# A change to a kernel

A Trainium2 kernel in raw Bass. Each change is traced through the code before it is run; then its result is given, and at the end why.

## The inputs

The reference program's inputs, by name, type and shape:

~~~text
L0_attn_x: float32 [2, 2048, 256]
L0_attn_w_attn: float32 [256, 768]
L0_attn_w_proj: float32 [256, 256]
L0_attn_lambda_q1: float32 [8]
L0_attn_lambda_q2: float32 [8]
L0_attn_lambda_k1: float32 [8]
L0_attn_lambda_k2: float32 [8]
L0_attn_gamma: float32 [16]
L0_ffn_gate_w: float32 [8, 256]
L0_ffn_beta: float32 [8]
L0_ffn_gate_proj_w: float32 [8, 256, 512]
L0_ffn_up_proj_w: float32 [8, 256, 512]
L0_ffn_down_proj_w: float32 [8, 512, 256]
L0_ffn_shared_gate_w: float32 [1, 256, 512]
L0_ffn_shared_up_w: float32 [1, 256, 512]
L0_ffn_shared_down_w: float32 [1, 512, 256]
L1_attn_in_proj_w: float32 [1024, 256]
L1_attn_conv_w: float32 [512, 1, 4]
L1_attn_conv_b: float32 [512]
L1_attn_x_proj_w: float32 [48, 512]
L1_attn_dt_proj_w: float32 [512, 16]
L1_attn_dt_proj_b: float32 [512]
L1_attn_A_log: float32 [512, 16]
L1_attn_D_skip: float32 [512]
L1_attn_out_proj_w: float32 [256, 512]
L1_ffn_k0: bool [512, 1024]
L1_ffn_k1: bool [1024, 1024]
L1_ffn_k2: bool [1024, 256]
L1_ffn_s0: float32 []
L1_ffn_s1: float32 []
L1_ffn_s2: float32 []
~~~

## The kernel

This version passes the check below. Parts that the changes do not touch are left out, as marked.

~~~python
import numpy as np
import concourse.bass as bass
from concourse import mybir
from contextlib import ExitStack
F32 = mybir.dt.float32
BF16 = mybir.dt.bfloat16
F16 = mybir.dt.float16
U32 = mybir.dt.uint32
U8 = mybir.dt.uint8
ACT = mybir.ActivationFunctionType
ALU = mybir.AluOpType
AX = mybir.AxisListType
# ... lines 13 to 50 left out
        self.eng, self.sem, self.per, self.n, self.base = eng, sem, per_turn, 0, 0
    def turn(self, base):
        self.base, self.n = base, 0
# ... lines 54 to 63 left out
def phase_norm_qkv(nc, io, keep, dram):
    with ExitStack() as ctx:
# ... lines 66 to 84 left out
        region = sb("region", [P, E])
        before = sb("before", [P, P])
# ... lines 87 to 238 left out
        def _(dve):
# ... lines 240 to 297 left out
            def place_rows(n):
                dve.wait_ge(ranked, n + 1 + CREDIT)
                c.after(dve.tensor_tensor(place[:], psK, region[:].unsqueeze(1).to_broadcast([P, TPB, E]), ALU.add))
# ... lines 301 to 323 left out
            def tables():
                dve.wait_ge(ranked, NBLK + 1 + CREDIT)
                c.after(dve.tensor_copy(count[:], psK[:, 0]))
                c.mark(dve.tensor_tensor(tail_f[:], count[:], region[:], ALU.add))
# ... lines 328 to 338 left out
                c.after(dve.scalar_tensor_tensor(out=shift[:], in0=starts[:], scalar=-float(P), in1=region[:],
# ... lines 340 to 363 left out
            c.mark(dve.tensor_scalar(region[:], iota_e, float(REG), None, ALU.mult))
# ... lines 365 to 540 left out
def phase_experts(nc, io, keep, dram):
    with ExitStack() as ctx:
# ... lines 543 to 566 left out
        def steps(eng, step, first, last):
            lo, hi = 4, RT - 2
            for i in range(first, lo):
                step(i, i % 2)
            with eng.Fori(0, (hi - lo) // 2) as j:
                for s in range(2):
                    step(2 * j + lo + s, s)
            for i in range(hi, last + 1):
                step(i, i % 2)
# ... lines 576 to 582 left out
        def _(sp):
# ... lines 584 to 594 left out
            def step(i, s):
# ... lines 596 to 599 left out
            steps(sp, step, -1, RT + 3)
# ... lines 601 to 603 left out
        def _(act):
            def step(i, s):
# ... lines 606 to 616 left out
            steps(act, step, 0, RT)
        @block.vector
        def _(dve):
            def step(i, s):
                if known(i + 1, 0):
                    dve.wait_ge(x_turned, i + 2 + CREDIT)
                    if known(i + 1, 2):
                        dve.wait_ge(gu_done, i + CREDIT)
                    dve.tensor_copy(xT[:, 1 - s], psX[:]).then_inc(xT_ready, 1)
                if known(i, 0):
                    dve.wait_ge(sg_ready, i + 1 + CREDIT)
                    if known(i, 2):
                        dve.wait_ge(h_turned, i - 1 + CREDIT)
                    dve.tensor_tensor(h[:, s], sg[:, s], psU[:, s], ALU.mult).then_inc(h_ready, 1)
                if known(i - 2, 0):
                    dve.wait_ge(d_done, i - 1 + CREDIT)
                    if known(i - 2, 2):
                        dve.wait_ge(y_out[s], 16 * half(i - 2, s) + CREDIT)
                    dve.tensor_copy(y[:, s], psY[:]).then_inc(y_ready, 1)
            steps(dve, step, -1, RT + 1)
        @block.tensor
        def _(pe):
            pe.wait_ge(keep["moe_w"], 16 * 3 * E)
            def turn_x(i, s):
                pe.wait_ge(x_in[s], 16 * half(i, s) + 16 + CREDIT)
                if known(i, 1):
                    pe.wait_ge(xT_ready, i + CREDIT)
                for k in range(KD):
                    ins = pe.transpose(psX[:, k], x[:, s, k * P:(k + 1) * P], keep["ident"][:])
                ins.then_inc(x_turned, 1)
            def step(i, s):
                if known(i, 0):
                    e = pe.value_load(at(keep["table"][0:1, 0], i), min_val=0, max_val=E - 1)
                    pe.wait_ge(xT_ready, i + 1 + CREDIT)
                    if known(i, 2):
                        pe.wait_ge(h_ready, i - 1 + CREDIT)
                    for w, dst in ((keep["wg"], psG), (keep["wu"], psU)):
                        for k in range(KD):
                            ins = pe.matmul(dst[:, s], xT[:, s, k], w[:, bass.ds(e, 1), k].rearrange("p o m -> p (o m)"),
                                            start=(k == 0), stop=(k == KD - 1))
                    ins.then_inc(gu_done, 1)
                if known(i + 1, 0):
                    turn_x(i + 1, 1 - s)
                if known(i - 2, 0):
                    e = pe.value_load(at(keep["table"][0:1, 0], i - 2), min_val=0, max_val=E - 1)
                    pe.wait_ge(hT_ready, i - 1 + CREDIT)
                    if known(i - 2, 1):
                        pe.wait_ge(y_ready, i - 2 + CREDIT)
                    for m in range(MT):
                        ins = pe.matmul(psY[:], hT[:, s, m], keep["wd"][:, bass.ds(e, 1), m].rearrange("p o d -> p (o d)"),
                                        start=(m == 0), stop=(m == MT - 1))
                    ins.then_inc(d_done, 1)
                if known(i - 1, 0):
                    pe.wait_ge(h_ready, i + CREDIT)
                    if known(i - 1, 2):
                        pe.wait_ge(hT_ready, i - 2 + CREDIT)
                    for m in range(MT):
                        ins = pe.transpose(psH[:, 1 - s, m], h[:, 1 - s, m * P:(m + 1) * P], keep["ident"][:])
                    ins.then_inc(h_turned, 1)
            steps(pe, step, -1, RT + 1)
def score_steps():
    out = []
    for c in range(BPB):
        for st in range(TPB * c + TPB):
            r = st - TPB * c
            first = c == 0 and st == 1
            out.append((c, st, 0 if r < 0 or first else P * r, first))
    return out
def max_items():
    diag = [tuple((i, i // TPB, P * (n + 1)) for i in range(n, ST_T, TPB)) for n in range(TPB)]
    masked = [diag[0], diag[1][:2], diag[1][2:]] + [(one,) for group in diag[2:] for one in group]
    full = [((i, ch, BLK),) for i in range(ST_T) for ch in range(i // TPB)]
    order = sorted([((n + 0.5) / len(part), part is full, n) for part in (masked, full) for n in range(len(part))])
    return [(a, (full if plain else masked)[n], not plain) for at, plain, n in order for a in range(2)]
def phase_attention(nc, io, keep, dram):
    with ExitStack() as ctx:
        sb = lambda name, shape, dt=F32: ctx.enter_context(nc.sbuf_tensor(name, shape, dt))
        ps = lambda name, shape, dt=F32: ctx.enter_context(nc.psum_tensor(name, shape, dt))
        sems = []
        sem = lambda name: credited(ctx, nc, sems, name)
# ... lines 697 to 703 stand in the diff
        FOLD = LAG + 3
        POST = FOLD + 3
        TURN = 2
        AHEAD = 0.26
        END = TOTAL + POST + 1
        LAST = [max(k for k, s in enumerate(STEPS) if s[0] == c) for c in range(BPB)]
        DIAG = [k for k, (c, st, off, first) in enumerate(STEPS) if st >= TPB * c]
        MIX = 3
        GATHER, MIX_AT = TPB * 3 + 1, TPB * 6 + 1
        HALF = P // 2
        KM = 6 * HD
        KS = KM + 3
        NEXT = TPB * BPB + 1
        kslab = [sb(f"kslab{u}", [P, T], BF16) for u in range(RING)]
        qslab = [sb(f"qslab{u}", [P, T], BF16) for u in range(RING)]
        vaug = [sb(f"vaug{u}", [P, ST_T, VW]) for u in range(2)]
        prob = [sb(f"prob{s}", [P, 2, BLK]) for s in range(BUFS)]
        pmax = sb("pmax", [P, 2, ST_T, BPB])
        nmax = sb("nmax", [P, 2 * ST_T])
        mT = sb("mT", [2 * ST_T, P])
        mrest = sb("mrest", [2 * ST_T, 2, P])
        mpart = sb("mpart", [2 * ST_T, 3, P], BF16)
        ident_b = sb("ident_b", [P, 2, P], BF16)
        mask_q = sb("mask_q", [P, 2, P], BF16)
        fold = sb("fold", [P, 2, OC])
        ov = [sb(f"ov{s}", [P, BLK]) for s in range(2)]
        o = sb("o_head", [P, 2, ST_T, 2, OC])
        rs = sb("rs", [P, ST_T, 2])
        rl = sb("rl", [P, ST_T])
        o1 = sb("o1", [P, ST_T, VD])
        o2 = sb("o2", [P, ST_T, VD])
        mix_x = [sb(f"mix_x{s}", [P, D]) for s in range(MIX)]
        mix_f = [sb(f"mix_f{s}", [P, D]) for s in range(MIX)]
        routed = [sb(f"routed{s}", [P, 2, D]) for s in range(2)]
        mix_w = sb("mix_w", [P, 2, D])
        mix_s = sb("mix_s", [P, D])
        lam_in = sb("lam_in", [P, 4, HD])
        lam_w = sb("lam_w", [P, 2, HD])
        lam_s = sb("lam_s", [P, 2])
        lam_e = sb("lam_e", [P, 2])
        lam = sb("lam", [P, 2])
        psS = [ps(f"psS{s}", [P, 2, BLK]) for s in range(2)]
        psR = [ps(f"psR{s}", [P, BLK]) for s in range(BANKS)]
        psV = ps("psVo", [P, BLK])
        lam_load = sem("b_lam_load")
        lam_step = sem("b_lam_step")
        lam_exp = sem("b_lam_exp")
        lam_ready = sem("b_lam_ready")
        masks = sem("b_masks")
        ones_ready = sem("b_ones_ready")
        setup = sem("b_setup")
        slab_in = [sem(f"b_slab_in{u}") for u in range(RING)]
        mrow_in = sem("b_mrow_in")
        scores_done = sem("b_scores_done")
        prob_ready = sem("b_prob_ready")
        prob_masked = sem("b_prob_masked")
        pv_done = sem("b_pv_done")
        ov_ready = sem("b_ov_ready")
        ring_full = sem("b_ring_full")
        ring_free = [sem(f"b_ring_free{s}") for s in range(BANKS)]
        nmax_ready = sem("b_nmax_ready")
        mchain = sem("b_mchain")
        mpart_ready = sem("b_mpart_ready")
        rs_chain = sem("b_rs_chain")
        rs_ready = sem("b_rs_ready")
        pchain = sem("b_pchain")
        v_ready = sem("b_v_ready")
        post_done = sem("b_post_done")
        mix_in = [sem(f"b_mix_in{s}") for s in range(MIX)]
        gathered = [ctx.enter_context(nc.semaphore(f"b_gathered{s}")) for s in range(2)]
        mix_step = sem("b_mix_step")
        mix_out = sem("b_mix_out")
        block = ctx.enter_context(nc.Block())
        q_rows = dram["q"].rearrange("b n x d t -> (b n) x d t")
        k_rows = dram["k"].rearrange("b n x d t -> (b n) x d t")
        v_rows = keep["v"][:].rearrange("p b h s d -> p (b h) s d")
        o_rows = keep["o"]
        def place_items():
            spans = [2 * (BLK - off) + 110 for c, st, off, first in STEPS]
            costs = [sum(w for i, ch, w in parts) + 100 for a, parts, masked in ITEMS]
            late, early, done = [[] for _ in STEPS], [[] for _ in STEPS], 0
            for x, cost in enumerate(costs):
                at = (done + cost / 2) / sum(costs) - AHEAD
                done += cost
                k, where = 0, (at if at >= 0 else at + 1) * sum(spans)
                while sum(spans[:k + 1]) < where:
                    k += 1
                (late if at >= 0 else early)[k].append(x)
            return late, early
        LATE, EARLY = place_items()
        K_TURN = max(k for k in range(NSTEP) if LATE[k]) + TURN
        assert K_TURN < NSTEP - TURN
        START = [("max", 0, x) for x in range(NITEM)] + [("turn", 0, 0)]
        START += [("max", 1, x) for k in range(NSTEP) for x in EARLY[k]]
        def fills_at(g):
            n, k = g // NSTEP, g % NSTEP
            got = []
            if n + 1 < NH:
                got += [("max", n + 1, x) for x in LATE[k]]
            if n + 2 < NH:
                got += [("max", n + 2, x) for x in EARLY[k]]
            if n + 1 < NH and k == K_TURN:
                got.append(("turn", n + 1, 0))
            for m in (n - 1, n):
                for c in range(BPB):
                    if 0 <= m < NH and NSTEP * m + LAST[c] + FOLD == g:
                        got.append(("fold", m, c))
            return got
        FILLS = [fills_at(g) for g in range(END)]
        PLACE = {fill: at for at, fill in enumerate(START + [x for fills in FILLS for x in fills])}
# ... lines 814 to 822 stand in the diff
        @block.sync
        def _(sp):
            for s in sems:
                sp.sem_inc(s, CREDIT)
            for w, name in enumerate(("lq1", "lk1", "lq2", "lk2")):
                sp.dma_start(lam_in[:, w, :], io[name].partition_broadcast(P)).then_inc(lam_load, 16)
            sp.wait_ge(ones_ready, 2 * RING + CREDIT)
            def load(n):
                u = n % RING
                if n >= RING:
                    sp.wait_ge(scores_done, NSTEP * (n - RING + 1) + CREDIT)
                for a in range(2):
                    row, lo = 2 * n + a, HALF * a
                    sp.dma_start(qslab[u][lo:lo + 3 * HD, :], q_rows[row, 0].unsqueeze(0).to_broadcast([3, HD, T]))\
                      .then_inc(slab_in[u], 16)
                    sp.dma_start(qslab[u][lo + 3 * HD:lo + 5 * HD, :], q_rows[row, 1].unsqueeze(0).to_broadcast([2, HD, T]))\
                      .then_inc(slab_in[u], 16)
                    sp.dma_start(qslab[u][lo + 5 * HD:lo + 6 * HD, :], q_rows[row, 2]).then_inc(slab_in[u], 16)
                    for at, count in ((0, 3), (3, 2), (5, 1)):
                        sp.dma_start(kslab[u][lo + at * HD:lo + (at + count) * HD, :],
                                     k_rows[row, 0:count].rearrange("x d t -> (x d) t")).then_inc(slab_in[u], 16)
            def maxima(n):
                sp.wait_ge(mpart_ready, n + 1 + CREDIT)
                for a in range(2):
                    for x in range(3):
                        row = HALF * a + KM + x
                        sp.dma_start(qslab[n % RING][row:row + 1, :].rearrange("o (i t) -> o i t", t=P),
                                     mpart[a * ST_T:(a + 1) * ST_T, x, :]).then_inc(mrow_in, 16)
            tile_rows = lambda t, n: t[n * P:(n + 1) * P, :]
            def mix_load(n):
                if n >= MIX:
                    sp.wait_ge(mix_step, 4 * (n - MIX + 1) + CREDIT)
                sp.dma_start(mix_x[n % MIX][:], tile_rows(io["x"], n)).then_inc(mix_in[n % MIX], 16)
                sp.dma_start(mix_f[n % MIX][:], tile_rows(dram["y"], n)).then_inc(mix_in[n % MIX], 16)
            def mix_store(n):
                sp.wait_ge(mix_step, 4 * (n + 1) + CREDIT)
                sp.dma_start(tile_rows(dram["xf"], n), mix_x[n % MIX][:]).then_inc(mix_out, 16)
                sp.wait_ge(mix_out, 16 * n + 16 + CREDIT)
            load(0)
            load(1)
            maxima(0)
            mix_load(0)
            mix_load(1)
            for n in range(2, NH):
                load(n)
                maxima(n - 1)
                if n > 2:
                    mix_store(n - 3)
                mix_load(n)
            maxima(NH - 1)
            for n in range(NH - 3, NH):
                mix_store(n)
        @block.gpsimd
        def _(pool):
            c = Chain(pool, masks)
            for u in range(RING):
                for a in range(2):
                    pool.memset(kslab[u][HALF * a + 32:HALF * a + HALF, :], 1.0).then_inc(ones_ready, 1)
            pool.wait_ge(ones_ready, 2 * RING + CREDIT)
            c.mark(pool.memset(ident_b[:], 0.0))
            c.mark(pool.memset(mask_q[:], 0.0))
            c.mark(pool.memset(fold[:], 0.0))
            c.wait()
            for a in range(2):
                rows = slice(HALF * a, HALF * a + HALF)
                for part in range(2):
                    c.mark(pool.affine_select(out=ident_b[rows, part], in_=ident_b[rows, part], compare_op=ALU.not_equal,
                                              fill=1.0, base=HALF * part, pattern=[[-1, P]], channel_multiplier=1))
                    c.mark(pool.affine_select(out=mask_q[rows, part], in_=mask_q[rows, part], compare_op=ALU.is_ge,
                                              fill=NEG, base=HALF * part, pattern=[[-1, P]], channel_multiplier=1))
            c.wait()
            for odd in range(2):
                c.after(pool.affine_select(out=fold[:], in_=fold[:], compare_op=ALU.not_equal, fill=1.0,
                                           base=-VW * odd, pattern=[[-2 * VW, 2], [-1, OC]], channel_multiplier=1))
            pool.wait_ge(setup, 1 + CREDIT)
            def values(n):
                if n >= 2:
                    pool.wait_ge(pv_done, NSTEP * (n - 1) + CREDIT)
                pool.tensor_copy(vaug[n % 2][:, :, 0:VD], v_rows[:, n]).then_inc(v_ready, 1)
            def cut_max(n):
                freed(pool, ("turn", n, 0))
                pool.wait_ge(mrow_in, 96 * n + CREDIT)
                pool.tensor_copy(mpart[:, 0], mT[:]).then_inc(mchain, 1)
                pool.wait_ge(mchain, 4 * n + 1 + CREDIT)
                pool.tensor_tensor(mrest[:, 0], mT[:], mpart[:, 0], ALU.subtract).then_inc(mchain, 1)
                pool.wait_ge(mchain, 4 * n + 2 + CREDIT)
                pool.tensor_copy(mpart[:, 1], mrest[:, 0]).then_inc(mchain, 1)
                pool.wait_ge(mchain, 4 * n + 3 + CREDIT)
                pool.tensor_tensor(mrest[:, 1], mrest[:, 0], mpart[:, 1], ALU.subtract).then_inc(mchain, 1)
                pool.wait_ge(mchain, 4 * n + 4 + CREDIT)
                pool.tensor_copy(mpart[:, 2], mrest[:, 1]).then_inc(mpart_ready, 1)
            def mask(n, k):
# ... lines 915 to 921 stand in the diff
                pool.wait_ge(rs_ready, n + 1 + CREDIT)
                pool.wait_ge(post_done, n + CREDIT)
                pool.tensor_tensor(o1[:], o[:, n % 2, :, 0, 0:VD], rs[:, :, 0:1].to_broadcast([P, ST_T, VD]), ALU.mult)\
                    .then_inc(pchain, 1)
                pool.tensor_tensor(o2[:], o[:, n % 2, :, 1, 0:VD], rl[:].unsqueeze(2).to_broadcast([P, ST_T, VD]),
                                   ALU.mult).then_inc(pchain, 1)
                pool.wait_ge(pchain, 2 * n + 2 + CREDIT)
                pool.tensor_tensor(o_rows[:, n], o1[:], o2[:], ALU.subtract).then_inc(post_done, 1)
            def gather(n):
                if n >= 2:
                    pool.wait_ge(mix_step, 4 * (n - 1) + CREDIT)
                for x in range(2):
                    at = x * TPB + n % TPB
                    pool.indirect_dma_start(routed[n % 2][:, x, :], None, dram["y"],
                                            bass.IndirectOffsetOnAxis(keep["yslot"][:, n // TPB, at:at + 1], 0))\
                        .then_inc(gathered[n % 2], 16)
            def mix(n, step):
                x, f, g = mix_x[n % MIX], mix_f[n % MIX], routed[n % 2]
                if step == 0:
                    pool.wait_ge(mix_in[n % MIX], 32 * (n // MIX + 1) + CREDIT)
                    pool.wait_ge(mix_step, 4 * n + CREDIT)
                    pool.tensor_tensor(mix_s[:], x[:], f[:], ALU.add).then_inc(mix_step, 1)
                elif step == 1:
                    pool.wait_ge(gathered[n % 2], 32 * (n // 2 + 1))
                    c = keep["c"][:, n // TPB].rearrange("p (x j) -> p x j", x=2)[:, :, n % TPB:n % TPB + 1]
                    pool.tensor_tensor(mix_w[:], g[:], c.to_broadcast([P, 2, D]), ALU.mult).then_inc(mix_step, 1)
                elif step == 2:
                    pool.wait_ge(mix_step, 4 * n + 2 + CREDIT)
                    pool.tensor_tensor(mix_s[:], mix_s[:], mix_w[:, 0], ALU.add).then_inc(mix_step, 1)
                else:
                    pool.wait_ge(mix_step, 4 * n + 3 + CREDIT)
                    pool.tensor_tensor(x[:], mix_s[:], mix_w[:, 1], ALU.add).then_inc(mix_step, 1)
            values(0)
            cut_max(0)
            values(1)
            for g in range(END):
                n, k = g // NSTEP, g % NSTEP
                if n < NH and k in DIAG:
                    mask(n, k)
                if 1 <= n < NH - 1 and k == FOLD:
                    values(n + 1)
                if n < NH and k == GATHER:
                    gather(n)
                if n < NH and MIX_AT <= k < MIX_AT + 4:
                    mix(n, k - MIX_AT)
                if n + 1 < NH and k == K_TURN:
                    cut_max(n + 1)
                for m, c in sums_at(g, POST):
                    if c == BPB - 1:
                        combine(m)
        @block.scalar
        def _(act):
            act.wait_ge(lam_step, 2 + CREDIT)
            act.activation(lam_e[:], lam_s[:], ACT.Exp).then_inc(lam_exp, 1)
            def exponentials(g):
                off = STEPS[g % NSTEP][2]
                act.wait_ge(scores_done, g + 1 + CREDIT)
                if g >= BUFS:
                    act.wait_ge(pv_done, g - BUFS + 1 + CREDIT)
                act.activation(prob[g % BUFS][:, :, off:BLK], psS[g % 2][:, :, off:BLK], ACT.Exp).then_inc(prob_ready, 1)
            def copy_sum(n, c):
                act.wait_ge(pv_done, NSTEP * n + LAST[c] + 1 + CREDIT)
                act.copy(ov[c % 2][:], psV[:]).then_inc(ov_ready, 1)
            def copy_fold(n, c):
                at = PLACE[("fold", n, c)]
                act.wait_ge(ring_full, at + 1 + CREDIT)
                if n >= 2:
                    act.wait_ge(post_done, n - 1 + CREDIT)
                act.copy(o[:, n % 2, TPB * c:TPB * c + TPB].rearrange("p i a d -> p (i a d)"),
                         psR[at % BANKS][:, 0:TPB * 2 * OC]).then_inc(ring_free[at % BANKS], 1)
            def copy_max(n):
                at = PLACE[("turn", n, 0)]
                act.wait_ge(ring_full, at + 1 + CREDIT)
                act.wait_ge(mpart_ready, n + CREDIT)
                act.copy(mT[:], psR[at % BANKS][0:2 * ST_T, 0:P]).then_inc(ring_free[at % BANKS], 1)
            copy_max(0)
            for g in range(END):
                if g < TOTAL:
                    exponentials(g)
                for kind, n, c in FILLS[g]:
# ... lines 1002 to 1005 left out
                for n, c in sums_at(g, LAG):
# ... lines 1007 to 1062 left out
        def _(pe):
# ... lines 1064 to 1069 left out
            def max_products(n, x):
                a, parts, masked = ITEMS[x]
                u, rows = n % RING, slice(HALF * a, HALF * a + KM)
                dst = take(("max", n, x))
                if x == 0:
                    pe.wait_ge(slab_in[u], 192 * (n // RING + 1) + CREDIT)
                for m, (i, ch, w) in enumerate(parts):
                    ins = pe.matmul(dst[:, m * w:(m + 1) * w], qslab[u][rows, i * P:(i + 1) * P],
                                    kslab[u][rows, ch * BLK:ch * BLK + w], start=(m == 0), stop=True,
                                    skip_group_check=True)
                if not masked:
                    ins.then_inc(ring_full, 1)
            def max_mask(n, x):
                a, parts, masked = ITEMS[x]
                if not masked:
                    return
                w = parts[0][2]
                dst = psR[PLACE[("max", n, x)] % BANKS][:, 0:len(parts) * w].rearrange("p (m w) -> p m w", w=w)
                rows = slice(HALF * a, HALF * a + HALF)
                for part in range(2):
                    ins = pe.matmul(dst[:, :, w - P:w], ident_b[rows, part],
                                    mask_q[rows, part].unsqueeze(1).to_broadcast([HALF, len(parts), P]),
                                    start=False, stop=(part == 1), skip_group_check=True)
                ins.then_inc(ring_full, 1)
            def turn_max(n):
                pe.wait_ge(nmax_ready, n + 1 + CREDIT)
                dst = take(("turn", n, 0))
                pe.transpose(dst[0:2 * ST_T, 0:P], nmax[:], keep["ident"][:]).then_inc(ring_full, 1)
            def fold_sum(n, c):
                pe.wait_ge(ov_ready, BPB * n + c + 1 + CREDIT)
                dst = take(("fold", n, c))
                for i in range(TPB):
                    ins = pe.matmul(dst[:, i * 2 * OC:(i + 1) * 2 * OC], ov[c % 2][:, i * P:(i + 1) * P],
                                    fold[:].rearrange("p a d -> p (a d)"), start=True, stop=True)
                ins.then_inc(ring_full, 1)
            def fills(got):
                for kind, n, x in got:
                    if kind == "max":
                        max_products(n, x)
                        max_mask(n, x)
                    elif kind == "fold":
                        fold_sum(n, x)
                    else:
                        turn_max(n)
            def scores(g, order):
                n, k = g // NSTEP, g % NSTEP
                u = n % RING
                c, st, off, first = STEPS[k]
                if k == 0:
                    pe.wait_ge(mrow_in, 96 * (n + 1) + CREDIT)
                if g >= 2:
                    pe.wait_ge(prob_ready, g - 1 + CREDIT)
                for a in order:
                    rows = slice(HALF * a, HALF * a + KS)
                    ins = pe.matmul(psS[g % 2][:, a, off:BLK], kslab[u][rows, st * P:(st + 1) * P],
                                    qslab[u][rows, c * BLK + off:(c + 1) * BLK], start=True, stop=True)
                ins.then_inc(scores_done, 1)
            def value_products(g):
                n, k = g // NSTEP, g % NSTEP
                c, st, off, first = STEPS[k]
                pe.wait_ge(prob_ready, g + 1 + CREDIT)
                if k in DIAG:
                    pe.wait_ge(prob_masked, len(DIAG) * n + DIAG.index(k) + 1 + CREDIT)
                if st == 0:
                    pe.wait_ge(v_ready, n + 1 + CREDIT)
                    pe.wait_ge(ov_ready, BPB * n + c + CREDIT)
                for a in range(2):
                    lo = (2 * a + st % 2) * VW
                    ins = pe.matmul(psV[lo:lo + VW, off:BLK], vaug[n % 2][:, st, :], prob[g % BUFS][:, a, off:BLK],
                                    start=(st < 2), stop=(st >= TPB * c + TPB - 2), skip_group_check=True)
                ins.then_inc(pv_done, 1)
            fills(START)
            for g in range(END):
                got = FILLS[g]
                lead = got[0] if got and got[0][0] == "max" else None
                if lead:
                    max_products(lead[1], lead[2])
                    got = got[1:]
                if g < TOTAL:
                    scores(g, (1, 0) if lead and ITEMS[lead[2]][0] == 0 else (0, 1))
# ... lines 1150 to 1158 stand in the diff
        ps = lambda name, shape, dt=F32: ctx.enter_context(nc.psum_tensor(name, shape, dt))
        sems = []
        sem = lambda name: credited(ctx, nc, sems, name)
        AHEAD = 2
        XF = 3
        wp = sb("wp", [P, KD, D])
        gamma = sb("gamma", [P, 1])
        wps = sb("wps", [P, KD, D])
        sq = sb("sq", [P, HEADS, TPB, VD])
        ss = sb("ss", [P, HEADS, TPB])
        var = sb("var", [P, HEADS, TPB])
        root = sb("root", [P, HEADS, TPB])
        inv = sb("inv", [P, HEADS, TPB])
        y = sb("y_c", [P, TPB, D])
        yT = sb("yT", [P, KD, BLK])
        xf = [sb(f"xf{s}", [P, TPB, D]) for s in range(XF)]
        x1 = [sb(f"x1{s}", [P, TPB, D]) for s in range(2)]
        stats = sb("stats_c", [P, TPB, 6])
        mv = sb("mv_c", [P, TPB, 2])
        vare = sb("vare", [P, TPB])
        std = sb("std_c", [P, TPB])
        rstd = sb("rstd_c", [P, TPB])
        xn = sb("xn_c", [P, TPB, D])
        xnT = [sb(f"xnT_c{s}", [P, KD, BLK]) for s in range(2)]
        psT = ps("psT_c", [P, KD, BLK])
        psO = [ps(f"psO{s}", [P, TPB, D]) for s in range(2)]
        psN = ps("psN", [P, KD, BLK])
        w_in = sem("c_w_in")
        w_ready = sem("c_w_ready")
        xf_in = [sem(f"c_xf_in{s}") for s in range(XF)]
        sq_ready = sem("c_sq_ready")
        ss_ready = sem("c_ss_ready")
        var_ready = sem("c_var_ready")
        root_ready = sem("c_root_ready")
        inv_ready = sem("c_inv_ready")
        y_ready = sem("c_y_ready")
        yT_done = sem("c_yT_done")
        yT_ready = sem("c_yT_ready")
        o_done = sem("c_o_done")
        x1_ready = sem("c_x1_ready")
        x1_out = [sem(f"c_x1_out{s}") for s in range(2)]
        stats_ready = sem("c_stats_ready")
        mv_ready = sem("c_mv_ready")
        vare_ready = sem("c_vare_ready")
        std_ready = sem("c_std_ready")
        rstd_ready = sem("c_rstd_ready")
        xn_ready = sem("c_xn_ready")
        xT_done = sem("c_xT_done")
        xnT_ready = sem("c_xnT_ready")
        xnT_out = [sem(f"c_xnT_out{s}") for s in range(2)]
        block = ctx.enter_context(nc.Block())
        def heads_of(n):
            b, q = n // BPB, n % BPB
            return keep["o"][:, b * HEADS:(b + 1) * HEADS, q * TPB:(q + 1) * TPB, :]
        rows = lambda t, n: t[n * BLK:(n + 1) * BLK, :].rearrange("(j p) d -> p j d", p=P)
        @block.sync
        def _(sp):
            for s in sems:
                sp.sem_inc(s, CREDIT)
            sp.dma_start(wp[:], io["w_proj"].rearrange("(k p) n -> p k n", p=P)).then_inc(w_in, 16)
            for g in range(P // VD):
                sp.dma_start(gamma[g * VD:(g + 1) * VD, :], io["gamma"].unsqueeze(1)).then_inc(w_in, 16)
            def load(n):
                if n >= XF:
                    sp.wait_ge(x1_ready, n - XF + 1 + CREDIT)
                sp.dma_start(xf[n % XF][:], rows(dram["xf"], n)).then_inc(xf_in[n % XF], 16)
            for n in range(XF):
                load(n)
            for n in range(NBLK):
                sp.wait_ge(x1_ready, n + 1 + CREDIT)
                sp.dma_start(rows(dram["x1"], n), x1[n % 2][:]).then_inc(x1_out[n % 2], 16)
                if n + XF < NBLK:
                    load(n + XF)
            for s in range(2):
                sp.wait_ge(x1_out[s], 16 * (NBLK // 2) + CREDIT)
                sp.wait_ge(xnT_out[s], 16 * (NBLK // 2) + CREDIT)
        @block.gpsimd
        def _(pool):
            for n in range(NBLK):
                pool.wait_ge(ss_ready, n + CREDIT)
# ... lines 1239 to 1368 left out
def phase_state_space(nc, io, keep, dram, out):
    with ExitStack() as ctx:
# ... lines 1371 to 1381 left out
        SEG = NS * PAIR
        AR, HR, CR, LAG, SPR = 5, 5, 6, 3, 4
# ... lines 1384 to 1551 left out
        def unit(g):
            blk, t = g // UNITS, g % UNITS
            pair, step = t // SEG, t % SEG
            return blk, t, pair * PAIR + step % PAIR, step // PAIR
# ... lines 1556 to 1812 left out
        def _(dve):
# ... lines 1814 to 1855 left out
            def cut_bc(nb, step):
                v, R = nb % 2, 2 * NS
                s = PLACE[(nb, "xd", 0)][0]
                if step == 0:
# ... lines 1860 to 1866 left out
                if step == 1:
# ... lines 1868 to 1870 left out
                if step == 2:
                    dve.wait_ge(xchain, 3 * nb + 2 + CREDIT)
                    dve.tensor_tensor(bc_rest[:], bc_rest[:], bc_mid[:], ALU.subtract).then_inc(xchain, 1)
                if step == 3:
# ... lines 1875 to 1928 left out
            for step in range(4):
                cut_bc(0, step)
            input_term(0)
            for g in range(ALL):
# ... lines 1933 to 1938 left out
                if t == LAG - 1 and blk:
                    for i in range(PAIR):
                        add_skip(blk - 1, PAIR + i)
                if t == SEG + LAG - 1:
# ... lines 1943 to 1969 left out
        def _(pe):
# ... lines 1971 to 2084 left out
            for g in range(ALL):
# ... lines 2086 to 2098 left out
                if g >= LAG:
                    add_state(g - LAG)
            for g in range(ALL - LAG, ALL):
# ... lines 2102 to 2166 left out
~~~

## The check

Each version is built for the chip and then run in the instruction-level simulator with its race detector on. The run must end, and the outputs must be finite and agree with the reference within bounds. A version can fail by a data race, a semaphore race, a deadlock, NaN or inf, wrong values, a read of memory that it has not written, or a refusal by the build. The simulator fills memory that was never written with NaN and refuses most reads of bytes that still belong to an earlier tile.

## Change 1, to the kernel above

~~~diff
--- before.py
+++ after.py
@@ -697,7 +697,8 @@
         STEPS, ITEMS = score_steps(), max_items()
         NSTEP, NITEM = len(STEPS), len(ITEMS)
         TOTAL = NH * NSTEP
-        BUFS = 8
+        BUFS = 12
+        GROUP = 4
         RING = 4
         BANKS = 3
         LAG = 4
@@ -814,9 +815,9 @@
         def freed(eng, fill):
             at = PLACE[fill]
             eng.wait_ge(ring_free[at % BANKS], at // BANKS + 1 + CREDIT)
-        def pairs_at(g):
-            p = (g - 1 - LAG) // 2
-            return [p] if g % 2 == (1 + LAG) % 2 and 0 <= p < TOTAL // 2 else []
+        def values_at(g):
+            at = g - LAG - GROUP + 1
+            return range(at, at + GROUP) if at % GROUP == 0 and 0 <= at < TOTAL else ()
         def sums_at(g, lag):
             return [(m, c) for m in (g // NSTEP - 1, g // NSTEP) for c in range(BPB)
                     if 0 <= m < NH and NSTEP * m + LAST[c] + lag == g]
@@ -915,7 +916,7 @@
                 c, st, off, first = STEPS[k]
                 w = 2 * P if first else P
                 pool.wait_ge(prob_ready, NSTEP * n + k + 1 + CREDIT)
-                region = prob[k % BUFS][:, :, off:off + w]
+                region = prob[(NSTEP * n + k) % BUFS][:, :, off:off + w]
                 pool.affine_select(out=region, in_=region, compare_op=ALU.is_ge, fill=0.0, base=BLK * c + off - P * st,
                                    pattern=[[0, 2], [1, w]], channel_multiplier=-1).then_inc(prob_masked, 1)
             def combine(n):
@@ -1150,9 +1151,8 @@
                 if lead:
                     max_mask(lead[1], lead[2])
                 fills(got)
-                for p in pairs_at(g):
-                    value_products(2 * p)
-                    value_products(2 * p + 1)
+                for step in values_at(g):
+                    value_products(step)
 def phase_project(nc, io, keep, dram):
     with ExitStack() as ctx:
         sb = lambda name, shape, dt=F32: ctx.enter_context(nc.sbuf_tensor(name, shape, dt))
~~~

### Trace

1. Hunks in diff order.
 - Constants: `BUFS` goes 8 to 12, which adds four SBUF tensors `prob8..prob11` of `[P, 2, BLK]` fp32. `GROUP = 4` is new. `LAG` stays 4, and `FOLD = 7` and `POST = 10` follow from it.
 - `pairs_at` becomes `values_at`, which hands out four step numbers instead of one pair.
 - `mask`: the slot index goes from `k % BUFS` to `(NSTEP * n + k) % BUFS`.
 - PE loop: `value_products(step)` runs for each step that `values_at(g)` gives. It touches `psV`, `prob`, `vaug` and `pv_done`.

2. Sizes. `TPB`, `BPB` and `BLK` are defined in omitted lines. PSUM has 8 banks per partition. With `BLK = 512` fp32, `psS` takes 2 x 2 banks, `psR` 3 and `psV` 1, exactly 8. With `P = 128`, `TPB = 4`. In the project phase `D = 256` gives `psT` 2, `psN` 2 and `psO` 4 banks, also 8. The mix handles one row tile per head step, so `ST_T = HEADS`. `VW = 32` fills `psV` by four quadrants, and `VD = 16` gives 16 heads, `ST_T = 16` and `BPB = 4`. `score_steps` then yields 4 + 8 + 12 + 16 = 40, so `NSTEP = 40`. For any `BPB`, `NSTEP` is a multiple of `TPB = 4`.

3. Does `values_at` visit each step once? `at = g - 7`, accepted when `at % 4 == 0` and `0 <= at < TOTAL`.
 - g = 7 gives 0..3, g = 11 gives 4..7, g = 47 gives 40..43.
 - At g = 3, `at = -4` fails `0 <= at`.
 - The last is `at = TOTAL - 4` at g = TOTAL + 3, below `END = TOTAL + 11`. `TOTAL` is a multiple of 4, so `at + 3` never passes `TOTAL - 1`.
 
 The newest step at an accepted g is g - 4, as the old pair gave. Coverage is complete and in order.

4. Can a group straddle two sums in `psV`? `LAST` is 3, 11, 23, 39, all 3 mod 4, so each group ends at or before a boundary and `st == 0` can only be a group's first member. Step 4 (c = 1, st = 0) is reached at g = 11 and waits `ov_ready >= 1`. `copy_sum(0, 0)` sits at ACT's g = LAST[0] + LAG = 7 and waits `pv_done >= 4`, supplied by PE's group at g = 7. PE therefore needs only ACT work belonging to g = 7. The same wait keeps PE off the `psV` bank while ACT reads it, so no bank collision appears there.

5. Can ACT and PE block each other over `prob`? `exponentials(g)` for g >= 12 waits `pv_done >= g - 11`, that is, step g - 12 finished. Before `scores(g)` PE has issued groups up to iteration g - 1.
 - g = 12: the group at 11 finished steps through 7; step 0 is needed.
 - g = 15, the worst phase: also through 7; step 3 is needed.
 - g = 47: the group at 43 went through 39; step 35 is needed.
 
 At least four steps of slack remain. `scores(g)` waits `prob_ready >= g - 1`, exponential g - 2, which ACT can reach by the same count. A group at g needs exponentials through g - 4 only. No cycle.

6. Do all printed users of `prob` agree on the slot? `exponentials` writes `prob[g % BUFS]` and `value_products` reads `prob[g % BUFS]`, with global g. 40 % 12 = 4, so the old `k % BUFS` would have picked slot 0 at n = 1, k = 0, while ACT writes slot 4. The new index gives (40 + 0) % 12 = 4. At n = 2, k = 39: 119 % 12 = 11 on both sides. With 8 buffers 40 % 8 = 0 explains why the local index sufficed before. This edit is needed and correct.

7. Is the mask ordered on both sides? Pool waits `prob_ready >= 40n + k + 1`; PE waits `prob_masked >= len(DIAG) * n + DIAG.index(k) + 1` before reading. ACT reuses the slot only after `pv_done` for the step twelve earlier, which itself followed the mask. `pv_done` is on the second matmul, and the TensorE skill page says matmuls complete in program order, so the count covers both reads. The chain exp, mask, matmul, exp is closed. The columns read are `off:BLK`, the same that ACT wrote, so new slots are never read before a write.

8. Do Pool's other waits still resolve?
 - `values(n + 1)` at k = 7 waits `pv_done >= 40n`. Steps through 40n - 1 are issued at PE's g = 40n + 3, needing masks only through 40n - 1, already issued by Pool. v_ready for head n + 1 is needed at PE's g = 40(n + 1) + 7, long after.
 - `cut_max(n + 1)` at `K_TURN` waits for the turn copy. PE runs `fills(got)` before its group, and ACT reaches `copy_max` after `exponentials(g)`, whose score precedes the fill. Pool has issued every mask up to that g by then.
 
 The DVE body and the ring handling in `take` are omitted, and no printed count they use has moved.

9. Does `fold_sum` or the reuse of `ov` shift? The fold for c = 0 is at PE g = 3 + 7 = 10 and waits `ov_ready >= 1`, met from g = 7. `ov[0]` is rewritten by `copy_sum(0, 2)` after `pv_done >= 24`, issued at PE g = 27, behind the fold at g = 10 on the same in-order engine. For c = 3 then c = 1 of the next head: the fold is at 46, the later group at 55. `copy_fold` is placed by `FOLD` and `combine` by `POST`, both unchanged.

10. Does the accumulation in `psV` survive? `start=(st < 2)` opens the even and odd chains in quadrants `(2a + st % 2) * 32`. Fold and score matmuls issued between groups target other banks. The PSUM skill page ties `first_mm` clearing to one bank and the written quadrants, so neither chain clears the other. The step order is that of the pairs, so the sums do not change.

11. SBUF space. Growth is 4 x 4096 = 16384 bytes per partition. With the inferred sizes: slabs 32768, `vaug` 4096, `prob` 49152, `ov` 4096, `o` about 4352, mix buffers 13312, and the rest about 6.5 KB, so the phase needs about 112 KiB. The `keep` tensors (`v`, `o`, tables, perhaps the expert weights) are allocated in omitted lines. With two batches `v` and `o` would add 64 KiB, near 176 KiB against about 208 KiB usable. Whether more stays live cannot be formed from the print. This is the one open risk.

12. Weighing. Grouping, slot indices, waits and the tail all close. The riskiest new access is Pool's in-place mask on a slot of the 12-deep ring, closed by `prob[(NSTEP * n + k) % BUFS]` matching `prob[g % BUFS]`. A refusal for lack of SBUF remains possible but is unsupported by a total. The forecast is a pass.

Verdict before the run: it passes the check (chance of passing: 88 in 100).

### Result

The version passed the check. It also gave the right result on a Trainium2 chip.

## Why change 1 passed

A near version failed with a data race:

~~~text
RaceCondition: Single-core race (core 0)
READ(prob0) without proper synchronization with prior op WRITE(prob0) which is Pool instruction #131, but this READ is only synchronized with Pool instructions through #130.
Prior Instruction I-4778 :  PL TensorScalarAffineSelect wait:S[b_prob_ready]>=38 out=[dt.float32@prob0_set:[[1024, 128], [512, 2], [1, 128]]] in=[R[Pool_zero], dt.float32@prob0_set:[[1024, 128], [512, 2], [1, 128]]] base=0 pattern=[[0, 2], [1, 128]] channel_multiplier=-1 compare_op=AluOpType.is_ge fill_value=nan  update:S[b_prob_masked]++1
[cut]
~~~

From that version to this one:

~~~diff
--- before.py
+++ after.py
@@ -917,5 +917,5 @@
                 w = 2 * P if first else P
                 pool.wait_ge(prob_ready, NSTEP * n + k + 1 + CREDIT)
-                region = prob[k % BUFS][:, :, off:off + w]
+                region = prob[(NSTEP * n + k) % BUFS][:, :, off:off + w]
                 pool.affine_select(out=region, in_=region, compare_op=ALU.is_ge, fill=0.0, base=BLK * c + off - P * st,
                                    pattern=[[0, 2], [1, w]], channel_multiplier=-1).then_inc(prob_masked, 1)
~~~

The easiest place to break is Pool's in-place mask. `BUFS` goes to 12, and 40 steps per head (`NSTEP`, inferred) is no multiple of 12, so a per-head index and the global index part after head 0. `exponentials` writes and `value_products` reads `prob[g % BUFS]`. Now `region = prob[(NSTEP * n + k) % BUFS]` names the same slot.

The near version kept `k % BUFS`. Its message names a Pool write of `prob0` waiting for 38. That fits n = 0, k = 36 with a credit of 1 (inferred), and 36 % 12 = 0. The unsynchronised reader is not printed. Likely it is Pool's own mask at n = 1, k = 0, which again takes slot 0. It waits for exponential 40. That waits for value step 28 and for score 40, which PE issues after value steps through 35, so neither wait covers mask 36. The right slot there is 40 % 12 = 4. By the code, step 40 would also have been multiplied unmasked (values not run).

If that reader is right, the race detector does not take Pool program order as ordering a Pool write before a later Pool read, so a wait or an explicit drain must. The GPSIMD skill page asks for such a wait where a different core wrote the partitions; these masks both cover all partitions, so its case is narrower than the detector's. In this version a slot's previous user is twelve steps back. Its mask reaches the next one through `prob_masked`, `pv_done`, `exponentials` and `prob_ready`. The old ring of 8 was protected by 40 % 8 = 0.

The trace in hindsight. Step 6 decided it: slot 4 against slot 0 at n = 1, k = 0. Step 7 gave the chain that orders reuse. Recounted: groups at g = 7, 11 and 47, slack of four steps in step 5, folds at 10 and 46, and growth of 16384 bytes all hold.

Step 6 saw the wrong slot but not that the first report would be a race, likely between two Pool accesses. The sizes in steps 2 and 11 rest on left-out constants; the message's strides 1024 and 512 confirm `BLK = 512`. The DVE body and `take` in step 8 were left out. The pass settles step 11's open space doubt, and the stated chip run gave the right result as well.

To carry over. When a buffer ring changes depth, check that every user, in-place masks included, derives the slot from the same global step, and whether the steps per head are still a multiple of the depth. A wrong slot on Pool can also pair two Pool accesses that no wait orders.
